# A change to a kernel

A Trainium2 kernel in raw Bass. Each change is traced through the code before it is run; then its result is given, and at the end why.

## The inputs

From the reference program:

~~~python
kernel_name = 'mk_early_fusion_d1_tok_img4096_r4_e81023'
~~~

The reference program's inputs, by name, type and shape:

~~~text
x: float32 [16, 128, 64, 2]
txt: float32 [16, 32, 1024]
L0_tok_log_dt: float32 [128]
L0_tok_B: float32 [128, 64, 2]
L0_tok_inv_A_real: float32 [128, 64]
L0_tok_A_imag: float32 [128, 64]
L0_attn_Wq: float32 [1024, 1024]
L0_attn_Wk: float32 [1024, 256]
L0_attn_Wv: float32 [1024, 256]
L0_attn_Wo: float32 [1024, 1024]
L0_ffn_weight: float32 [1024, 1024]
L0_ffn_bias: float32 [1024]
L0_ffn_gate_w: float32 [8, 1024]
L0_ffn_in_channel_scale: float32 [8, 1024]
L0_ffn_out_channel_scale: float32 [8, 1024]
~~~

## The kernel

This version passes the check below. Parts that the changes do not touch are left out, as marked.

~~~python
import concourse.bass as bass
from concourse import mybir
from contextlib import ExitStack
import numpy as np
F32 = mybir.dt.float32
F16 = mybir.dt.float16
BF16 = mybir.dt.bfloat16
I32 = mybir.dt.int32
ALU = mybir.AluOpType
ACT = mybir.ActivationFunctionType
AX = mybir.AxisListType
P = 128
HEADS = 128
CH = 16
MODES = 64
LEN = 1024
JL = 128
IH = LEN // JL
ROUND = 12582912.0
TURN = 6.283184
HC = 8
def s4d_block(nc, par_d, xr_d, xi_d, digit_d, phase_d, h_d):
    with ExitStack() as ctx:
        def sb(name, shape, dt=F32):
            return ctx.enter_context(nc.sbuf_tensor(name, shape, dt))
        def sem(name):
            return ctx.enter_context(nc.semaphore(name))
        par = sb("s4_par", [P, 5, HEADS])
        xr = sb("s4_xr", [P, HEADS, CH])
# ... lines 30 to 42 stand in the diff
        low = sb("s4_low", [P, HEADS, JL])
        whole = sb("s4_whole", [P, HC, JL])
        ang = sb("s4_ang", [P, 2, HC, JL])
        lowp = sb("s4_lowp", [P, 2, HC, JL])
        g1 = sb("s4_g1", [P, 2, HC, IH, CH])
        g2 = sb("s4_g2", [P, 2, HC, IH, CH])
        ptmp = g1[:, :, :, :, :].rearrange("p s h i c -> p (s h i c)").rearrange("p (a h i) -> p a h i", a=2, i=IH)
        pang = g2[:, :, :, :, :].rearrange("p s h i c -> p (s h i c)").rearrange("p (a h i) -> p a h i", a=2, i=IH)
        hall = sb("s4_hall", [P, IH * CH, HEADS])
        ps = [[ctx.enter_context(nc.psum_tensor(f"s4_ps{s}{b}", [P, 4, P], F32)) for b in range(2)] for s in range(2)]
        loaded, loaded_x = sem("s4_loaded"), sem("s4_loaded_x")
        chain = sem("s4_chain")
# ... lines 55 to 72 stand in the diff
            sp.dma_start(digit[:, :], digit_d).then_inc(loaded, 16)
# ... lines 74 to 85 stand in the diff
            def link(ins):
                done[0] += 1
                ins.then_inc(chain, 1)
# ... lines 89 to 96 stand in the diff
                link(v.scalar_tensor_tensor(a, b, -0.693145751953125, a, ALU.mult, ALU.add))
                link(v.scalar_tensor_tensor(a, b, -1.42860682030941723e-6, a, ALU.mult, ALU.add))
                link(v.tensor_scalar(c, a, 1.0 / 5040, None, ALU.mult))
                for k in (720, 120, 24, 6, 2, 1):
# ... lines 101 to 115 stand in the diff
            link(v.tensor_scalar(turns[:, :], t[3], -1.0, None, ALU.mult))
            def fraction(out, y, shift):
                link(v.tensor_scalar(out, y, shift, ROUND, ALU.add, ALU.add))
                return v.scalar_tensor_tensor(out, out, ROUND, y, ALU.subtract, ALU.subtract)
            fraction(t[4], turns[:, :], 0.0).then_inc(trig_in, 1)
            fraction(t[5], turns[:, :], 0.25).then_inc(trig_in, 1)
            link(v.tensor_tensor(ptmp[:, 0, :, :], turns[:, :].unsqueeze(2).broadcast_to([P, HEADS, IH]),
# ... lines 123 to 130 stand in the diff
            dve.wait_ge(trig_out, 2)
            zr, zi, br, bi = t[8], t[9], par[:, 3, :], par[:, 4, :]
            link(v.tensor_tensor(zr, ez[:, :], t[5], ALU.mult))
            link(v.tensor_tensor(zi, ez[:, :], t[4], ALU.mult))
            link(v.tensor_scalar(zr, zr, 1.0, None, ALU.subtract))
            link(v.tensor_tensor(t[0], br, zr, ALU.mult))
            link(v.tensor_tensor(t[1], bi, zi, ALU.mult))
            link(v.tensor_tensor(t[10], t[0], t[1], ALU.subtract))
            link(v.tensor_tensor(t[0], br, zi, ALU.mult))
# ... lines 140 to 149 stand in the diff
            dve.wait_ge(trig_out, 4)
            dve.wait_ge(expo_out, 1)
            fr = t[8].unsqueeze(2).broadcast_to([P, HEADS, IH])
            fi = t[9].unsqueeze(2).broadcast_to([P, HEADS, IH])
            psin, pcos = pang[:, 0, :, :], pang[:, 1, :, :]
            link(v.tensor_tensor(psin, psin, pamp[:, :, :], ALU.mult))
            link(v.tensor_tensor(pcos, pcos, pamp[:, :, :], ALU.mult))
            a, b = ptmp[:, 0, :, :], ptmp[:, 1, :, :]
            link(v.tensor_tensor(a, pcos, fr, ALU.mult))
            link(v.tensor_tensor(b, psin, fi, ALU.mult))
            link(v.tensor_tensor(y1[0:MODES, :, :], a[0:MODES], b[0:MODES], ALU.subtract))
            link(v.tensor_tensor(y2[MODES:P, :, :], b[MODES:P], a[MODES:P], ALU.subtract))
            link(v.tensor_tensor(a, pcos, fi, ALU.mult))
            link(v.tensor_tensor(b, psin, fr, ALU.mult))
            link(v.tensor_tensor(a, a, b, ALU.add))
            link(v.tensor_scalar(y2[0:MODES, :, :], a[0:MODES], -1.0, None, ALU.mult))
# ... lines 166 to 205 stand in the diff
        def _(act):
# ... lines 207 to 241 stand in the diff
EPS = 1e-5
XS = 32.0
SHIFT = 4096.0
QKB = 5
A0, A1, BT = slice(0, 128), slice(128, 256), slice(256, 320)
FRONT = ["mean1", "var1", *(f"qk{j}{ab}" for j in (4, 0, 1, 2, 3) for ab in "ab"), "v01", "v2", "maxT"]
USES = ("atA00 atA01 atA10 atA11 atB o0 o1 mean1 o2 o3 o4 var1 o5 o6 o7 qk4a qk4b mean2 qk0a qk0b qk1a qk1b var2 "
# ... lines 249 to 252 left out
assert len(USES) % BANKS == 0
# ... lines 254 to 267 left out
def rest(nc, D, h_d, out_d):
    with ExitStack() as ctx:
        def sb(name, shape, dt=F32):
            return ctx.enter_context(nc.sbuf_tensor(name, shape, dt))
        def sem(name):
            return ctx.enter_context(nc.semaphore(name))
        wqk = sb("wqk", [P, 2, KB, QKB * 256], F16)
        wv = sb("wv", [P, 2, KB, 256], F16)
        wo = sb("wo", [P, 2, KB, DIM], F16)
        wf = sb("wf", [P, KB, DIM], F16)
        wg = sb("wg", [P, 2, KB, EXPERTS], F16)
        experts = sb("experts", [4 * EXPERTS, 2, DIM], F16)
        inv = sb("inv", [P, 8])
        fac = sb("fac", [P, 8])
        bias = sb("bias", [P, KB])
# ... lines 283 to 290 left out
        consts = sb("consts", [P, 8])
        weights_block(nc, D, locals())
        pairs_block(nc, D, h_d, out_d, locals())
def weights_block(nc, D, W):
    with ExitStack() as ctx:
        def sb(name, shape, dt=F32):
            return ctx.enter_context(nc.sbuf_tensor(name, shape, dt))
# ... lines 298 to 304 stand in the diff
        mx = sb("wl_largest", [P, 8])
        mxa = sb("wl_largest_all", [P, 8])
        scale = sb("scale", [P, 8])
        ehi = sb("ehi", [4 * EXPERTS, 2, DIM], F16)
# ... lines 309 to 324 stand in the diff
            sp.dma_start(emask[:, :], D["masks"]).then_inc(ld_c, 16)
# ... lines 326 to 337 stand in the diff
        def _(act):
            def hi(dst, src, k):
# ... lines 340 to 355 stand in the diff
            done = [0]
            def link(ins):
                done[0] += 1
                ins.then_inc(chain, 1)
                dve.wait_ge(chain, done[0])
            def largest(k, src, rows=slice(0, P)):
                return v.tensor_reduce(mx[rows, k:k + 1], src, AX.XY if len(src.shape) > 2 else AX.X, ALU.max, apply_absolute_value=True)
            def scales(cols):
                link(v.tensor_scalar(mxa[:, cols], mxa[:, cols], 1e-30, 1e30, ALU.max, ALU.min))
                link(v.tensor_scalar(inv[:, cols].bitcast(I32), mxa[:, cols].bitcast(I32), 0x7F800000, None, ALU.bitwise_and))
                v.tensor_scalar(scale[:, cols].bitcast(I32), inv[:, cols].bitcast(I32), -1.0, float(254 << 23), ALU.mult, ALU.add).then_inc(sc_ready, 1)
# ... lines 367 to 389 stand in the diff
            v.tensor_copy(W["identb"][:, :], emask[:, 0:P])
            v.tensor_copy(W["avg"][:, :], emask[:, P:2 * P])
# ... lines 392 to 403 stand in the diff
            for e in range(2):
# ... lines 405 to 418 stand in the diff
            pass
def pairs_block(nc, D, h_d, out_d, W):
    with ExitStack() as ctx:
        def sb(name, shape, dt=F32):
            return ctx.enter_context(nc.sbuf_tensor(name, shape, dt))
        def sem(name):
            return ctx.enter_context(nc.semaphore(name))
        wqk, wv, wo, wf, wg, experts, fac, bias = (W[n] for n in ("wqk", "wv", "wo", "wf", "wg", "experts", "fac", "bias"))
# ... lines 427 to 441 left out
        vv = sb("vv", [P, 2, 3, NKV, HD + 1], F16)
        att = sb("att", [P, 10, NKV, HD])
# ... lines 444 to 452 left out
        g1 = sb("g1_", [P, 3, 1])
# ... lines 454 to 457 left out
        sa = [ctx.enter_context(nc.psum_tensor(f"sa{b}", [P, 512], F32)) for b in range(3)]
        po = ctx.enter_context(nc.psum_tensor("po", [P, 512], F32))
        h_loaded, res_loaded, stored = sem("h_loaded"), sem("res_loaded"), sem("stored")
        stacked = [sem(f"stacked{j}") for j in range(QKB)]
        rows_loaded = sem("rows_loaded")
        pj_full = [sem(f"pj_full{b}") for b in range(BANKS)]
        pj_free = [sem(f"pj_free{b}") for b in range(BANKS)]
        sa_full = [sem(f"sa_full{b}") for b in range(3)]
        sa_free = [sem(f"sa_free{b}") for b in range(3)]
        po_full, po_free = sem("po_full"), sem("po_free")
        dchain, achain = {"front": sem("dchain_front"), "back": sem("dchain_back")}, {i: sem(f"achain{i}") for i in (1, 2)}
        init = sem("init")
        sum_ready, squared, rough, norm_ready, hi_made, x_ready = (
            {i: sem(f"{name}{i}") for i in (1, 2)} for name in ("sum_ready", "squared", "rough", "norm_ready", "hi_made", "x_ready"))
        rot_ready, rot_hi, rope_ready = sem("rot_ready"), sem("rot_hi"), sem("rope_ready")
        v_hi, qb_ready = sem("v_hi"), sem("qb_ready")
        split_hi, split_ready = ([sem(f"{name}{r}") for r in range(3)] for name in ("split_hi", "split_ready"))
        split_used = [sem("split_used0"), sem("split_used1"), po_full]
        at_hi = sem("at_hi")
        gexp_in, gexp_out, rout_ready = sem("gexp_in"), sem("gexp_out"), sem("rout_ready")
        y_hi, y_ready = sem("y_hi"), sem("y_ready")
        f_done = sem("f_done")
# ... lines 480 to 489 left out
        def steps(eng, program):
            program(Step(-1, back=False))
            with eng.Fori(0, NPAIR - 1) as p:
                program(Step(p))
            program(Step(NPAIR - 1, front=False))
        BB = [slice(256, 288), slice(288, 320)]
        AB = [A0, A1]
        @block.sync
        def _(sp):
            def step(s):
                p, q = s.p, s.q
                if s.front and s.back:
                    sp.wait_ge(y_ready, KB * p + CREDIT)
                if s.front:
                    sp.dma_start(xc[:, :, 0:256], h_d[q, :, :, :, :].rearrange("j i b h -> j i (b h)")).then_inc(h_loaded, 16)
                    sp.dma_start(xc[:, :, 256:320], D["txt"][q, :, :, :]).then_inc(h_loaded, 16)
                if s.back:
                    sp.wait_ge(stored, 16 * p + CREDIT)
                    sp.dma_start(h2[:, :, 0:256], h_d[p, :, :, :, :].rearrange("j i b h -> j i (b h)")).then_inc(res_loaded, 16)
                    sp.dma_start(h2[:, :, 256:320], D["txt"][p, :, :, :]).then_inc(res_loaded, 16)
                if s.front:
                    for n, j in enumerate((4, 0, 1, 2, 3)):
                        sp.wait_ge(rope_ready, QKB * q + n + 1)
                        parts = (0, 1, 0) if j == 4 else (0, 0, 1)
                        for g, hl in enumerate(parts):
                            for ab in range(2):
                                r = 32 * g + 16 * ab
                                dst = ks[r:r + 16, :, :] if j == 4 else qs[r:r + 16, 8 * j:8 * j + 8, :]
                                sp.dma_start(dst, rt[:, n % 2, ab, hl, :]).then_inc(stacked[n], 16)
                    read(sp, "maxT", s)
                    for hl in range(2):
                        sp.dma_start(qs[96 + hl:97 + hl, :, 0:256], mt[:, hl, 0:256]).then_inc(rows_loaded, 16)
                        for b in range(2):
                            sp.dma_start(qs[96 + hl:97 + hl, :, BB[b]].rearrange("p (k h) q -> p k h q", h=4),
                                         mt[0:NKV, hl, 256 + 128 * b:384 + 128 * b].rearrange("p (h q) -> p h q", h=4)).then_inc(rows_loaded, 16)
                if s.back:
                    sp.wait_ge(f_done, KB * (p + 1))
                    sp.dma_start(out_d[p, :, :, :], h2[:, :, :]).then_inc(stored, 16)
            steps(sp, step)
            sp.wait_ge(stored, 16 * NPAIR + CREDIT)
        @block.tensor
        def _(pe):
# ... lines 532 to 536 left out
            def split_product(out, w_hi, w_lo, x, cols=slice(0, T)):
                for k in range(KB):
                    mm(out, w_hi(k), x[:, 0, k, cols], start=(k == 0), stop=False)
                    mm(out, w_hi(k), x[:, 1, k, cols], start=False, stop=False)
                    last = mm(out, w_lo(k), x[:, 0, k, cols], start=False, stop=(k == KB - 1))
                return last
# ... lines 543 to 547 left out
            def step(s):
                p, q = s.p, s.q
                def scores(kv):
                    for b in range(2):
                        pe.wait_ge(sa_free[b], 16 * p + 8 + kv + CREDIT)
                        s_ = sa[b][:, :].rearrange("p (h q) -> p h q", h=4)
                        mm(s_, identb[:, :], maskK[:, 0:P].unsqueeze(1).broadcast_to([P, 4, P]), start=True, stop=False, skip_group_check=True)
                        mm(s_, ks[0:98, kv, AB[b]], qs[0:98, 4 * kv:4 * kv + 4, AB[b]],
# ... lines 556 to 560 left out
                    s_ = sa[2][:, 256:512].rearrange("p (b h q) -> p b h q", b=2, h=4)
                    mm(s_, identb[:, :], maskK[:, P:].rearrange("p (b q) -> p b q", b=2).unsqueeze(2).broadcast_to([P, 2, 4, 32]),
                       start=True, stop=False, skip_group_check=True)
                    mm(s_, ks[0:98, kv, 192:320], qs[0:98, 4 * kv:4 * kv + 4, BT].rearrange("p h (b q) -> p b h q", b=2),
                       start=False, stop=True, skip_group_check=True).then_inc(sa_full[2], 1)
                def values(kv):
                    pe.wait_ge(po_free, NKV * p + kv + CREDIT)
                    o = po[:, 0:330].rearrange("p (n d) -> p n d", n=10)
                    def weighted(n, terms):
                        for i, (sl, c, t) in enumerate(terms):
                            c = slice(c, c + 128)
                            mm(o[:, n, :], ph[:, 0, sl, c], vv[:, 0, t, kv, :], start=(i == 0), stop=False)
                            mm(o[:, n, :], ph[:, 0, sl, c], vv[:, 1, t, kv, :], start=False, stop=False)
                            last = mm(o[:, n, :], ph[:, 1, sl, c], vv[:, 0, t, kv, :], start=False, stop=(i == len(terms) - 1))
                        return last
                    for b in range(2):
                        pe.wait_ge(split_ready[b], NKV * p + kv + 1)
                        for h in range(4):
                            last = weighted(4 * b + h, [(b, 128 * h, b)])
                        last.then_inc(split_used[b], 1)
                    pe.wait_ge(split_ready[2], NKV * p + kv + 1)
                    for b in range(2):
                        last = weighted(8 + b, [(2, 128 * b, b), (2, 256 + 128 * b, 2)])
                    last.then_inc(po_full, 1)
                def attention():
# ... lines 586 to 592 left out
                    for kh in range(2):
                        for b in range(2):
                            ps, f = bank(f"atA{kh}{b}", s)
                            for h in range(4):
                                last = nc.tensor.transpose(ps[:, 128 * h:128 * h + 128], att[:, 4 * b + h, 4 * kh:4 * kh + 4, :].rearrange("p k d -> p (k d)"), ident[:, :])
                            last.then_inc(f, 1)
                    ps, f = bank("atB", s)
                    for kh in range(2):
                        for b in range(2):
                            last = nc.tensor.transpose(ps[:, 256 * kh + 128 * b:256 * kh + 128 * b + 128], att[:, 8 + b, 4 * kh:4 * kh + 4, :].rearrange("p k d -> p (k d)"), ident[:, :])
                    last.then_inc(f, 1)
                    read(pe, "atB", s)
                def o_product(m):
                    ps, f = bank(f"o{m}", s)
                    c = slice(128 * m, 128 * m + 128)
                    split_product(ps[:, 0:T], lambda k: wo[:, 0, k, c], lambda k: wo[:, 1, k, c], x2).then_inc(f, 1)
                def qk_product(j):
                    for a in range(2):
                        ps, f = bank(f"qk{j}{'ab'[a]}", s)
                        c = slice(256 * j + 128 * a, 256 * j + 128 * a + 128)
                        split_product(ps[:, 0:T], lambda k: wqk[:, 0, k, c], lambda k: wqk[:, 1, k, c], x1).then_inc(f, 1)
                def v_product(t):
# ... lines 615 to 618 left out
                    cols = (A0, A1, slice(192, 320))[t]
                    o = ps[:, 256 * (t % 2):256 * (t % 2) + 256]
                    for k in range(KB):
                        mm(o, x1[:, 0, k, cols], wv[:, 0, k, :], start=(k == 0), stop=False)
                        mm(o, x1[:, 0, k, cols], wv[:, 1, k, :], start=False, stop=False)
                        last = mm(o, x1[:, 1, k, cols], wv[:, 0, k, :], start=False, stop=(k == KB - 1))
                    if t >= 1:
                        last.then_inc(f, 1)
                def maxima_scores(kv):
# ... lines 628 to 632 left out
                    for b in range(2):
# ... lines 634 to 636 left out
                        for h in range(4):
                            last = mm(s[:, h, :], qs[0:96, 4 * kv + h, AB[b]], ks[0:96, kv, AB[b]], start=False, stop=(h == 3), skip_group_check=True)
                        last.then_inc(sa_full[b], 1)
# ... lines 640 to 642 left out
                    for b in range(2):
                        texts = qb[0:96, b, 4 * kv:4 * kv + 4, :].rearrange("p h q -> p (h q)")
                        mm(s[:, b, 0:128], texts, ks[0:96, kv, AB[b]], start=True, stop=False, skip_group_check=True)
                        last = mm(s[:, b, 128:160], texts, ks[0:96, kv, BB[b]], start=False, stop=(b == 1), skip_group_check=True)
                    last.then_inc(sa_full[2], 1)
                def maxima_by_head():
# ... lines 649 to 653 left out
                    for b in range(2):
                        last = nc.tensor.transpose(ps[0:NKV, 256 + 128 * b:384 + 128 * b], mxb[:, b, :], ident[:, :])
                    last.then_inc(f, 1)
                def gate_logits():
                    pe.wait_ge(x_ready[2], p + 1)
                    ps, f = bank("gate", s)
                    for t, cols in enumerate((A0, A1, BT)):
                        n = 64 if t == 2 else P
                        o = ps[0:n, 8 * t:8 * t + 8]
                        for k in range(KB):
                            mm(o, x2[:, 0, k, cols], wg[:, 0, k, :], start=(k == 0), stop=False)
                            mm(o, x2[:, 0, k, cols], wg[:, 1, k, :], start=False, stop=False)
                            last = mm(o, x2[:, 1, k, cols], wg[:, 0, k, :], start=False, stop=(k == KB - 1))
                    last.then_inc(f, 1)
                def routing_by_expert():
# ... lines 669 to 671 left out
                    for t, cols in enumerate((A0, A1, BT)):
                        n = 64 if t == 2 else P
                        last = nc.tensor.transpose(pt[:, cols], rr[0:n, t, :, :].rearrange("p a e -> p (a e)"), ident16[0:n, 0:n])
                    last.then_inc(f, 1)
                    read(pe, "routT", s)
                def in_scale(m):
                    ps, f = bank(f"in{m}", s)
                    mm(ps[:, 0:T], experts[:, 0, 128 * m:128 * m + 128], rT[:, :], start=True, stop=True).then_inc(f, 1)
                def ffn_product(m):
                    c = slice(128 * m, 128 * m + 128)
                    ps, f = bank(f"os{m}", s)
                    mm(ps[:, 0:T], experts[:, 1, c], rT[:, :], start=True, stop=True).then_inc(f, 1)
                    ps, f = bank(f"f{m}", s)
                    if m == 0:
                        pe.wait_ge(y_ready, KB * (p + 1) + CREDIT)
                    for k in range(KB):
                        mm(ps[:, 0:T], wf[:, k, c], x2[:, 0, k, :], start=(k == 0), stop=False)
                        last = mm(ps[:, 0:T], wf[:, k, c], x2[:, 1, k, :], start=False, stop=(k == KB - 1))
                    last.then_inc(f, 1)
# ... lines 691 to 740 left out
        def _(act):
            A = nc.scalar.activation
            nc.scalar.preload_act_table_set("natural_log_exp_and_others")
            def step(s):
# ... lines 745 to 748 left out
                def rough_rstd(i, pair):
                    ps = full(act, f"var{i}", s)
                    A(rstd[:, :], ps[:, 0:T], ACT.Ln, bias=consts[:, 0:1]).then_inc(achain[i], 1)
                    act.wait_ge(achain[i], pair + 1)
                    A(rstd[:, :], rstd[:, :], ACT.Exp, scale=-0.5).then_inc(rough[i], 1)
# ... lines 754 to 763 left out
                def v_high(t):
                    ps = full(act, "v01" if t < 2 else "v2", s)
                    A(vv[:, 0, t, :, 0:HD], ps[:, 256 * (t % 2):256 * (t % 2) + 256].rearrange("p (k d) -> p k d", k=NKV),
                      ACT.Copy, scale=1.0 / XS).then_inc(v_hi, 1)
# ... lines 768 to 770 left out
                def attention():
                    for kv in range(NKV):
                        for r in range(3):
# ... lines 774 to 776 left out
                            A(pf[:, r, :], sa[r][:, :], ACT.Exp, scale=fac[:, 0:1]).then_inc(sa_free[r], 1)
# ... lines 778 to 807 left out
                if s.back:
                    act.wait_ge(gexp_in, p + 1)
                    A(gl[:, :, :], gl[:, :, :], ACT.Exp, scale=fac[:, 2:3]).then_inc(gexp_out, 1)
# ... lines 811 to 820 left out
                if s.back:
                    for m in range(KB):
# ... lines 823 to 825 left out
                        A(os_[:, m % 2, :], ps[:, 0:T], ACT.Copy, scale=fac[:, 3:4]).then_inc(free(f"os{m}"), 1)
            steps(act, step)
        @block.gpsimd
        def _(pool):
            g = nc.gpsimd
            for s in (*pj_free, *sa_free, po_free, stored, y_ready, *stacked):
                pool.sem_inc(s, CREDIT)
# ... lines 833 to 835 left out
            g.memset(vv[:, 0, :, :, HD:HD + 1], 1.0).then_inc(init, 1)
            with pool.Fori(0, NPAIR) as p:
                for kv in range(NKV):
                    pool.wait_ge(split_hi[2], NKV * p + kv + 1)
                    g.tensor_tensor(ph[:, 1, 2, :], pf[:, 2, :], ph[:, 0, 2, :], ALU.subtract).then_inc(split_ready[2], 1)
        @block.vector
        def _(dve):
# ... lines 843 to 845 left out
            def step(s):
                p, q = s.p, s.q
                n_own = {"front": 0, "back": 0}
                def own(part, ins):
                    n_own[part] += 1
                    ins.then_inc(dchain[part], 1)
# ... lines 852 to 871 left out
                def low(i, pair, x, dst):
# ... lines 873 to 894 left out
                def v_low(t):
                    ps = full(dve, "v01" if t < 2 else "v2", s)
                    dve.wait_ge(v_hi, 3 * q + (2 if t < 2 else 3))
                    lo = v.scalar_tensor_tensor(vv[:, 1, t, :, 0:HD], ps[:, 256 * (t % 2):256 * (t % 2) + 256].rearrange("p (k d) -> p k d", k=NKV),
# ... lines 899 to 907 left out
                def maxima_split():
# ... lines 909 to 912 left out
                    for rows, cols in areas:
                        lo = v.scalar_tensor_tensor(mt[0:rows, 1, cols], ps[0:rows, cols], -1.0 / SHIFT, mt[0:rows, 0, cols], ALU.mult, ALU.subtract)
# ... lines 915 to 920 left out
                def attention():
# ... lines 922 to 939 left out
                    for kh in range(2):
                        lo = v.tensor_tensor(x2[:, 1, 4 * kh:4 * kh + 4, BT].rearrange("p h (b q) -> p b h q", b=2),
# ... lines 942 to 1046 left out
def fusion_kernel(nc, D, out_d):
    h_d = nc.dram_tensor("tok_result", (NPAIR, P, IH, 2, HEADS), F32, kind="Internal").ap()
    s4d_block(nc, D["par"], D["xr"], D["xi"], D["digit"], D["phase"], h_d)
    rest(nc, D, h_d, out_d)
def kernel(x, txt, L0_tok_log_dt, L0_tok_B, L0_tok_inv_A_real, L0_tok_A_imag, L0_attn_Wq, L0_attn_Wk, L0_attn_Wv,
# ... lines 1052 to 1056 left out
    def blocks(w, rows=None):
# ... lines 1058 to 1061 left out
    wq, wk, wv, wo, wf, wb, wg, ics, ocs = (np.asarray(a) for a in (
        L0_attn_Wq, L0_attn_Wk, L0_attn_Wv, L0_attn_Wo, L0_ffn_weight, L0_ffn_bias, L0_ffn_gate_w,
        L0_ffn_in_channel_scale, L0_ffn_out_channel_scale))
    arrays = {}
    arrays["par"] = np.stack([np.tile(log_dt, (P, 1)), twice(inv_a.T), twice(a_im.T), twice(B[..., 0].T), twice(B[..., 1].T)], 1)
# ... lines 1067 to 1070 left out
    cols = ((8 * j + h) * HD + 2 * i + a).reshape(-1)
# ... lines 1072 to 1080 left out
    arrays["digit"] = np.tile(np.concatenate([np.arange(JL), JL * np.arange(IH)]).astype(np.float32), (P, 1))
    phase = np.zeros((P, 4), np.float32)
# ... lines 1083 to 1086 left out
    ang = np.repeat(inv_freq, 8)[:, None] * pos[None]
# ... lines 1088 to 1102 left out
    feed, D = {}, {}
# ... lines 1104 to 1106 left out
        D[name] = nc.dram_tensor(f"in_{name}", value.shape, F32, kind="ExternalInput").ap()
# ... lines 1108 to 1114 left out
~~~

## The check

Each version is built for the chip and then run in the instruction-level simulator with its race detector on. The run must end, and the outputs must be finite and agree with the reference within bounds. A version can fail by a data race, a semaphore race, a deadlock, NaN or inf, wrong values, a read of memory that it has not written, or a refusal by the build. The simulator fills memory that was never written with NaN and refuses most reads of bytes that still belong to an earlier tile. The race detector takes semaphore waits and drains, with what follows from them, as order. Queue order serves between TensorE's matmuls and transposes, except in the row-tile case below; on another engine it does not order a compute instruction's write after an earlier compute instruction's read, whatever the distance. It also counts as data races, when nothing orders them, two engines on one PSUM bank and 32-partition quadrant, reads included; two matmuls from different row tiles of one tiling mode into one bank and quadrant; and two Pool instructions in which different Q7 cores both read or both write the same 16 partitions, the cores being counted from each operand's start partition. A wait on an engine's compute instruction covers its earlier compute instructions. Most reads of SBUF or PSUM bytes last written under another tensor's name are refused, padding included.

## Change 1, to the kernel above

~~~diff
--- before.py
+++ after.py
@@ -30,13 +30,13 @@
         xi = sb("s4_xi", [P, HEADS, CH])
         digit = sb("s4_digit", [P, JL + IH])
         phase = sb("s4_phase", [P, 4])
-        dt_ = sb("s4_dt", [P, HEADS])
-        ea = sb("s4_ea", [P, HEADS])
+        dtea = sb("s4_dtea", [P, 2, HEADS])
+        dt_, ea = dtea[:, 0, :], dtea[:, 1, :]
         decay = sb("s4_decay", [P, HEADS])
         turns = sb("s4_turns", [P, HEADS])
         ez = sb("s4_ez", [P, HEADS])
         small = sb("s4_small", [P, 12, HEADS])
-        smalli = sb("s4_smalli", [P, HEADS], I32)
+        smalli = sb("s4_smalli", [P, 2, HEADS], I32)
         pamp = sb("s4_pamp", [P, HEADS, IH])
         y1 = sb("s4_y1", [P, HEADS, IH])
         y2 = sb("s4_y2", [P, HEADS, IH])
@@ -55,18 +55,14 @@
         expo_in, expo_out = sem("s4_expo_in"), sem("s4_expo_out")
         low_amp = sem("s4_low_amp")
         trig_in, trig_out = sem("s4_trig_in"), sem("s4_trig_out")
-        chunk_step = sem("s4_chunk_step")
-        y_ready = sem("s4_y_ready")
-        ang_in, ang_out = sem("s4_ang_in"), sem("s4_ang_out")
-        gi_ready = sem("s4_gi_ready")
-        ps_full = [[sem(f"s4_ps_full{s}{b}") for b in range(2)] for s in range(2)]
-        ops_free = [ps_full[s][1] for s in range(2)]
-        copied = [sem("s4_copied_vector"), sem("s4_copied_scalar")]
+        y_ready, low_product = sem("s4_y_ready"), sem("s4_low_product")
+        whole_ready, ang_rounded, ang_in, ang_out = sem("s4_whole_ready"), sem("s4_ang_rounded"), sem("s4_ang_in"), sem("s4_ang_out")
+        gr_ready, gi_ready, g_ready, low_ready = sem("s4_gr_ready"), sem("s4_gi_ready"), sem("s4_g_ready"), sem("s4_low_ready")
+        multiplied, copied = sem("s4_multiplied"), sem("s4_copied")
         stored = sem("s4_stored")
         block = ctx.enter_context(nc.Block())
         NCHUNK = HEADS // HC
-        def copy_out(copy, q, s, b):
-            copy(hall[:, :, bass.ds(q * HC + 4 * b, 4)], ps[s][b][:, :, :].rearrange("p h c -> p c h")).then_inc(copied[b], 1)
+        FREE = 2
         @block.sync
         def _(sp):
             sp.dma_start(par[:, :, :], par_d).then_inc(loaded, 16)
@@ -74,12 +70,13 @@
             sp.dma_start(phase[:, :], phase_d).then_inc(loaded, 16)
             sp.dma_start(xr[:, :, :], xr_d).then_inc(loaded_x, 16)
             sp.dma_start(xi[:, :, :], xi_d).then_inc(loaded_x, 16)
-            sp.wait_ge(copied[0], NCHUNK + 1)
-            sp.wait_ge(copied[1], NCHUNK + 1)
-            for pr in range(CH // 2):
-                for b in range(2):
-                    sp.dma_start(h_d[pr, :, :, b, :], hall[:, 2 * pr + b:IH * CH:CH, :]).then_inc(stored, 16)
-            sp.wait_ge(stored, 16 * CH)
+            for half in range(2):
+                sp.wait_ge(copied, NCHUNK // 2 * (half + 1) + FREE)
+                heads = slice(HEADS // 2 * half, HEADS // 2 * (half + 1))
+                for pr in range(CH // 2):
+                    for b in range(2):
+                        sp.dma_start(h_d[pr, :, :, b, heads], hall[:, 2 * pr + b:IH * CH:CH, heads]).then_inc(stored, 16)
+            sp.wait_ge(stored, 2 * 16 * CH)
         @block.vector
         def _(dve):
             done = [0]
@@ -89,8 +86,8 @@
                 dve.wait_ge(chain, done[0])
             v = nc.vector
             t = [small[:, k, :] for k in range(12)]
-            def exact_exp(out, x):
-                a, b, c = t[0], t[1], t[2]
+            def exact_exp(out, x, n):
+                a, b, c = (small[:, n * k:n * k + n, :] for k in range(3))
                 link(v.tensor_scalar(a, x, 88.0, -87.0, ALU.min, ALU.max))
                 link(v.tensor_scalar(b, a, 1.4426950408889634, ROUND, ALU.mult, ALU.add))
                 link(v.tensor_scalar(b, b, ROUND, None, ALU.subtract))
@@ -101,15 +98,14 @@
                     link(v.scalar_tensor_tensor(c, c, 1.0 / k, a, ALU.add, ALU.mult))
                 link(v.tensor_scalar(c, c, 1.0, None, ALU.add))
                 link(v.tensor_scalar(b, b, 127.0, 8388608.0, ALU.add, ALU.mult))
-                link(v.tensor_copy(smalli[:, :], b))
-                link(v.tensor_tensor(out, c, smalli[:, :].bitcast(F32), ALU.mult))
+                link(v.tensor_copy(smalli[:, 0:n, :], b))
+                link(v.tensor_tensor(out, c, smalli[:, 0:n, :].bitcast(F32), ALU.mult))
             dve.wait_ge(loaded, 48)
-            exact_exp(dt_[:, :], par[:, 0, :])
-            exact_exp(ea[:, :], par[:, 1, :])
-            link(v.scalar_tensor_tensor(decay[:, :], ea[:, :], -1.0, dt_[:, :], ALU.mult, ALU.mult))
+            exact_exp(dtea[:, :, :], par[:, 0:2, :], 2)
+            link(v.scalar_tensor_tensor(decay[:, :], ea, -1.0, dt_, ALU.mult, ALU.mult))
             v.tensor_tensor(pamp[:, :, :], decay[:, :].unsqueeze(2).broadcast_to([P, HEADS, IH]),
                             digit[:, JL:].unsqueeze(1).broadcast_to([P, HEADS, IH]), ALU.mult).then_inc(expo_in, 1)
-            link(v.tensor_tensor(turns[:, :], par[:, 2, :], dt_[:, :], ALU.mult))
+            link(v.tensor_tensor(turns[:, :], par[:, 2, :], dt_, ALU.mult))
             link(v.tensor_scalar(turns[:, :], turns[:, :], float(1 / (2 * np.pi)), None, ALU.mult))
             link(v.tensor_scalar(t[3], turns[:, :], ROUND, None, ALU.add))
             link(v.scalar_tensor_tensor(t[3], t[3], ROUND, turns[:, :], ALU.subtract, ALU.subtract))
@@ -123,8 +119,8 @@
                                  digit[:, JL:].unsqueeze(1).broadcast_to([P, HEADS, IH]), ALU.mult))
             fraction(pang[:, 0, :, :], ptmp[:, 0, :, :], 0.0).then_inc(trig_in, 1)
             fraction(pang[:, 1, :, :], ptmp[:, 0, :, :], 0.25).then_inc(trig_in, 1)
-            exact_exp(ez[:, :], decay[:, :])
-            link(v.tensor_tensor(t[6], ea[:, :], ea[:, :], ALU.mult))
+            exact_exp(ez[:, :].unsqueeze(1), decay[:, :].unsqueeze(1), 1)
+            link(v.tensor_tensor(t[6], ea, ea, ALU.mult))
             link(v.tensor_tensor(t[7], par[:, 2, :], par[:, 2, :], ALU.mult))
             link(v.tensor_tensor(t[6], t[6], t[7], ALU.add))
             link(v.reciprocal(t[6], t[6]))
@@ -140,10 +136,10 @@
             link(v.tensor_tensor(t[1], bi, zr, ALU.mult))
             link(v.tensor_tensor(t[11], t[0], t[1], ALU.add))
             link(v.tensor_tensor(t[0], t[11], par[:, 2, :], ALU.mult))
-            link(v.tensor_tensor(t[1], t[10], ea[:, :], ALU.mult))
+            link(v.tensor_tensor(t[1], t[10], ea, ALU.mult))
             link(v.tensor_tensor(t[0], t[0], t[1], ALU.subtract))
             link(v.scalar_tensor_tensor(t[8], t[0], 2.0, t[6], ALU.mult, ALU.mult))
-            link(v.tensor_tensor(t[0], t[11], ea[:, :], ALU.mult))
+            link(v.tensor_tensor(t[0], t[11], ea, ALU.mult))
             link(v.tensor_tensor(t[1], t[10], par[:, 2, :], ALU.mult))
             link(v.tensor_tensor(t[0], t[0], t[1], ALU.add))
             link(v.scalar_tensor_tensor(t[9], t[0], -2.0, t[6], ALU.mult, ALU.mult))
@@ -166,40 +162,48 @@
             v.tensor_scalar(y1[MODES:P, :, :], a[MODES:P], -1.0, None, ALU.mult).then_inc(y_ready, 1)
             dve.wait_ge(y_ready, 1)
             dve.wait_ge(loaded_x, 32)
-            with dve.Fori(0, NCHUNK // 2) as it:
-                steps = [0]
-                def step(ins):
-                    steps[0] += 1
-                    ins.then_inc(chunk_step, 1)
-                    dve.wait_ge(chunk_step, 10 * it + steps[0])
+            def angle(q, s):
+                dve.wait_ge(whole_ready, q + 1)
+                dve.wait_ge(low_ready, q + 1)
+                v.tensor_scalar(ang[:, s], whole[:, :, :], phase[:, 0:1], ROUND, ALU.add, ALU.add).then_inc(ang_rounded, 1)
+                dve.wait_ge(ang_rounded, q + 1)
+                v.scalar_tensor_tensor(ang[:, s], ang[:, s], ROUND, whole[:, :, :], ALU.subtract, ALU.subtract).then_inc(ang_in, 1)
+            def operands(q, s):
+                hs = bass.ds(q * HC, HC)
+                dve.wait_ge(multiplied, q + 1)
+                v.tensor_tensor(g1[:, s], xr[:, hs, :].unsqueeze(2).broadcast_to([P, HC, IH, CH]),
+                                y1[:, hs, :].unsqueeze(3).broadcast_to([P, HC, IH, CH]), ALU.mult).then_inc(gr_ready, 1)
+                dve.wait_ge(gr_ready, q + 1)
+                dve.wait_ge(gi_ready, q + 1)
+                v.tensor_tensor(g1[:, s], g1[:, s], g2[:, s], ALU.add).then_inc(g_ready, 1)
+                dve.wait_ge(ang_out, q + 1)
+                v.tensor_tensor(lowp[:, s], low[:, hs, :], ang[:, s], ALU.mult).then_inc(low_ready, 1)
+            angle(0, 0)
+            with dve.Fori(0, NCHUNK // 2 - 1) as it:
                 for s in range(2):
-                    q = 2 * it + s
-                    hs = bass.ds(q * HC, HC)
-                    step(v.tensor_tensor(whole[:, :, :], turns[:, hs].unsqueeze(2).broadcast_to([P, HC, JL]),
-                                         digit[:, 0:JL].unsqueeze(1).broadcast_to([P, HC, JL]), ALU.mult))
-                    step(v.tensor_scalar(ang[:, s], whole[:, :, :], phase[:, 0:1], ROUND, ALU.add, ALU.add))
-                    v.scalar_tensor_tensor(ang[:, s], ang[:, s], ROUND, whole[:, :, :], ALU.subtract, ALU.subtract).then_inc(ang_in, 1)
-                    dve.wait_ge(ops_free[s], it + 1)
-                    step(v.tensor_tensor(g1[:, s], xr[:, hs, :].unsqueeze(2).broadcast_to([P, HC, IH, CH]),
-                                         y1[:, hs, :].unsqueeze(3).broadcast_to([P, HC, IH, CH]), ALU.mult))
-                    dve.wait_ge(gi_ready, q + 1)
-                    step(v.tensor_tensor(g1[:, s], g1[:, s], g2[:, s], ALU.add))
-                    dve.wait_ge(ang_out, q + 1)
-                    step(v.tensor_tensor(lowp[:, s], low[:, hs, :], ang[:, s], ALU.mult))
-                    dve.wait_ge(ps_full[s][0], it + 1)
-                    copy_out(v.tensor_copy, q, s, 0)
-                assert steps[0] == 10
+                    angle(2 * it + s + 1, 1 - s)
+                    operands(2 * it + s, s)
+            angle(NCHUNK - 1, 1)
+            for s in range(2):
+                operands(NCHUNK - 2 + s, s)
         @block.gpsimd
         def _(pool):
-            for s in (*ops_free, *copied):
-                pool.sem_inc(s, 1)
+            for s in (ang_in, g_ready, low_ready, multiplied, copied):
+                pool.sem_inc(s, FREE)
+            pool.wait_ge(expo_in, 1)
+            half = slice(HEADS // 2, HEADS)
+            nc.gpsimd.tensor_tensor(low[:, half, :], decay[:, half].unsqueeze(2).broadcast_to([P, HEADS // 2, JL]),
+                                    digit[:, 0:JL].unsqueeze(1).broadcast_to([P, HEADS // 2, JL]), ALU.mult).then_inc(low_product, 1)
             pool.wait_ge(y_ready, 1)
             pool.wait_ge(loaded_x, 32)
             with pool.Fori(0, NCHUNK // 2) as it:
                 for s in range(2):
                     q = 2 * it + s
                     hs = bass.ds(q * HC, HC)
-                    pool.wait_ge(ops_free[s], it + 1)
+                    pool.wait_ge(ang_in, q + FREE)
+                    nc.gpsimd.tensor_tensor(whole[:, :, :], turns[:, hs].unsqueeze(2).broadcast_to([P, HC, JL]),
+                                            digit[:, 0:JL].unsqueeze(1).broadcast_to([P, HC, JL]), ALU.mult).then_inc(whole_ready, 1)
+                    pool.wait_ge(g_ready, q + 1)
                     nc.gpsimd.tensor_tensor(g2[:, s], xi[:, hs, :].unsqueeze(2).broadcast_to([P, HC, IH, CH]),
                                             y2[:, hs, :].unsqueeze(3).broadcast_to([P, HC, IH, CH]), ALU.mult).then_inc(gi_ready, 1)
         @block.scalar
@@ -207,35 +211,48 @@
             s_ = nc.scalar
             act.wait_ge(expo_in, 1)
             s_.activation(pamp[:, :, :], pamp[:, :, :], ACT.Exp).then_inc(expo_out, 1)
-            with act.Fori(0, HEADS // 4) as it:
-                for k in range(4):
-                    s_.activation(low[:, bass.ds(4 * it + k, 1), :], digit[:, 0:JL].unsqueeze(1), ACT.Exp,
-                                  scale=decay[:, bass.ds(4 * it + k, 1)]).then_inc(low_amp, 1)
+            def low_amplitudes(first, heads):
+                with act.Fori(first // 4, (first + heads) // 4) as it:
+                    for k in range(4):
+                        s_.activation(low[:, bass.ds(4 * it + k, 1), :], digit[:, 0:JL].unsqueeze(1), ACT.Exp,
+                                      scale=decay[:, bass.ds(4 * it + k, 1)]).then_inc(low_amp, 1)
+            low_amplitudes(0, HEADS // 4)
             act.wait_ge(trig_in, 4)
             for k, tile in enumerate((small[:, 4, :], small[:, 5, :], pang[:, 0, :, :], pang[:, 1, :, :])):
                 if k % 2:
                     s_.activation(tile, tile, ACT.Sin, scale=-TURN, bias=phase[:, 3:4]).then_inc(trig_out, 1)
                 else:
                     s_.activation(tile, tile, ACT.Sin, scale=-TURN).then_inc(trig_out, 1)
-            with act.Fori(0, NCHUNK // 2) as it:
+            low_amplitudes(HEADS // 4, HEADS // 4)
+            act.wait_ge(low_product, 1)
+            s_.activation(low[:, HEADS // 2:, :], low[:, HEADS // 2:, :], ACT.Exp).then_inc(low_amp, 1)
+            def sines(q, s):
+                act.wait_ge(ang_in, q + 1 + FREE)
+                s_.activation(ang[:, s], ang[:, s], ACT.Sin, scale=-TURN, bias=phase[:, 1:2]).then_inc(ang_out, 1)
+            def copy_out(q, s):
+                act.wait_ge(multiplied, q + 1 + FREE)
+                for b in range(2):
+                    last = s_.copy(hall[:, :, bass.ds(q * HC + 4 * b, 4)], ps[s][b][:, :, :].rearrange("p h c -> p c h"))
+                last.then_inc(copied, 1)
+            sines(0, 0)
+            with act.Fori(0, NCHUNK // 2 - 1) as it:
                 for s in range(2):
-                    q = 2 * it + s
-                    act.wait_ge(ang_in, q + 1)
-                    s_.activation(ang[:, s], ang[:, s], ACT.Sin, scale=-TURN, bias=phase[:, 1:2]).then_inc(ang_out, 1)
-                    act.wait_ge(ps_full[s][1], it + 2)
-                    copy_out(s_.copy, q, s, 1)
+                    sines(2 * it + s + 1, 1 - s)
+                    copy_out(2 * it + s, s)
+            sines(NCHUNK - 1, 1)
+            for s in range(2):
+                copy_out(NCHUNK - 2 + s, s)
         @block.tensor
         def _(pe):
             with pe.Fori(0, NCHUNK // 2) as it:
                 for s in range(2):
                     q = 2 * it + s
-                    pe.wait_ge(chunk_step, 10 * it + 5 * s + 5)
-                    for b in range(2):
-                        pe.wait_ge(copied[b], q + 1)
-                        for k in range(4):
-                            last = nc.tensor.matmul(ps[s][b][:, k, :], lowp[:, s, 4 * b + k, :],
-                                                    g1[:, s, 4 * b + k].rearrange("p i c -> p (i c)"), start=True, stop=True)
-                        last.then_inc(ps_full[s][b], 1)
+                    pe.wait_ge(low_ready, q + 1 + FREE)
+                    pe.wait_ge(copied, q + 1)
+                    for k in range(HC):
+                        last = nc.tensor.matmul(ps[s][k // 4][:, k % 4, :], lowp[:, s, k, :],
+                                                g1[:, s, k].rearrange("p i c -> p (i c)"), start=True, stop=True)
+                    last.then_inc(multiplied, 1)
 DIM, T, NPAIR, KB = 1024, 320, 8, 8
 NQ, NKV, HD = 32, 8, 32
 EXPERTS = 8
@@ -298,7 +315,8 @@
         def sem(name):
             return ctx.enter_context(nc.semaphore(name))
         raw = sb("raw", [P, KB, 1024])
-        raw2 = sb("raw2", [P, KB, 1024])
+        rawkv = sb("rawkv", [P, KB, 512])
+        rawo = sb("rawo", [P, KB, 1024])
         rawg = sb("rawg", [P, KB, EXPERTS])
         rawe = sb("rawe", [4 * EXPERTS, 2, DIM])
         emask = sb("emask", [P, 4 * P + 32 + 64])
@@ -309,16 +327,19 @@
         elo = sb("elo", [4 * EXPERTS, 2, DIM], F16)
         wqk, wv, wo, wf, wg, experts, inv, fac = (W[n] for n in ("wqk", "wv", "wo", "wf", "wg", "experts", "inv", "fac"))
         consts = W["consts"]
-        ld_c, ld_a, ld_b, ld_e = sem("wl_const"), sem("wl_raw"), sem("wl_raw2"), sem("wl_experts")
+        ld_c, ld_kv, ld_o, ld_f, ld_e = (sem(f"wl_{name}") for name in ("const", "wkv", "wo", "wf", "experts"))
+        ld_q = [sem("wl_wq0"), sem("wl_wq1")]
+        mxq = sb("wl_largest_q", [P, 2])
         chain, mx_ready, all_ready = sem("wl_chain"), sem("wl_mx"), sem("wl_all")
         sc_ready, hi_ready, lo_ready, sign_ready = sem("wl_scale"), sem("wl_hi"), sem("wl_lo"), sem("wl_sign")
         block = ctx.enter_context(nc.Block())
-        raw_t = {"q": (raw, 1024), "k": (raw2, 256), "v": (raw2, 256), "o": (raw, 1024)}
         @block.sync
         def _(sp):
-            sp.dma_start(raw[:, :, :], D["wq"]).then_inc(ld_a, 16)
-            sp.dma_start(raw2[:, :, 0:256], D["wk"]).then_inc(ld_b, 16)
-            sp.dma_start(raw2[:, :, 256:512], D["wv"]).then_inc(ld_b, 16)
+            for half in range(2):
+                blocks = slice(KB // 2 * half, KB // 2 * (half + 1))
+                sp.dma_start(raw[:, blocks, :], D["wq"][:, blocks, :]).then_inc(ld_q[half], 16)
+            sp.dma_start(rawkv[:, :, 0:256], D["wk"]).then_inc(ld_kv, 16)
+            sp.dma_start(rawkv[:, :, 256:512], D["wv"]).then_inc(ld_kv, 16)
             sp.dma_start(rawg[:, :, :], D["wg"]).then_inc(ld_e, 16)
             sp.dma_start(rawe[:, :, :], D["we"]).then_inc(ld_e, 16)
             sp.dma_start(consts[:, :], D["consts"]).then_inc(ld_e, 16)
@@ -326,12 +347,12 @@
             sp.dma_start(W["cosT"][:, :], D["cos"]).then_inc(ld_c, 16)
             sp.dma_start(W["sinT"][:, :], D["sin"]).then_inc(ld_c, 16)
             sp.dma_start(W["bias"][:, :], D["bias"]).then_inc(ld_c, 16)
-            sp.wait_ge(lo_ready, 3)
-            sp.dma_start(raw[:, :, :], D["wo"]).then_inc(ld_a, 16)
-            sp.dma_start(raw2[:, :, :], D["wf"]).then_inc(ld_b, 16)
+            sp.dma_start(rawo[:, :, :], D["wo"]).then_inc(ld_o, 16)
+            sp.wait_ge(lo_ready, 1)
+            sp.dma_start(raw[:, :, :], D["wf"]).then_inc(ld_f, 16)
         @block.gpsimd
         def _(pool):
-            for n, cols in ((1, slice(0, 3)), (2, slice(4, 7)), (3, slice(3, 4))):
+            for n, cols in ((1, slice(0, 1)), (2, slice(1, 3)), (3, slice(4, 7)), (4, slice(3, 4))):
                 pool.wait_ge(mx_ready, n)
                 nc.gpsimd.partition_all_reduce(mxa[:, cols], mx[:, cols], P, bass.bass_isa.ReduceOp.max).then_inc(all_ready, 1)
         @block.scalar
@@ -340,16 +361,17 @@
                 nc.scalar.activation(dst, src, ACT.Copy, scale=scale[:, k:k + 1]).then_inc(hi_ready, 1)
             act.wait_ge(sc_ready, 1)
             hi(wqk[:, 0, :, 0:1024], raw[:, :, :], 0)
-            hi(wqk[:, 0, :, 1024:1280], raw2[:, :, 0:256], 1)
-            hi(wv[:, 0], raw2[:, :, 256:512], 2)
             act.wait_ge(sc_ready, 2)
+            hi(wqk[:, 0, :, 1024:1280], rawkv[:, :, 0:256], 1)
+            hi(wv[:, 0], rawkv[:, :, 256:512], 2)
+            act.wait_ge(sc_ready, 3)
             hi(wg[:, 0], rawg[:, :, :], 4)
             for e in range(2):
                 nc.scalar.activation(ehi[:, e], rawe[:, e], ACT.Copy, scale=scale[0:32, 5 + e:6 + e]).then_inc(hi_ready, 1)
-            act.wait_ge(ld_b, 48)
-            nc.scalar.activation(wf[:, :, :], raw2[:, :, :], ACT.Sign).then_inc(sign_ready, 1)
-            act.wait_ge(sc_ready, 3)
-            hi(wo[:, 0], raw[:, :, :], 3)
+            act.wait_ge(sc_ready, 4)
+            hi(wo[:, 0], rawo[:, :, :], 3)
+            act.wait_ge(ld_f, 16)
+            nc.scalar.activation(wf[:, :, :], raw[:, :, :], ACT.Sign).then_inc(sign_ready, 1)
         @block.vector
         def _(dve):
             v = nc.vector
@@ -367,23 +389,21 @@
             def lo(dst, src, hi_, k, rows=slice(0, P)):
                 return v.scalar_tensor_tensor(dst, src, scale[rows, k:k + 1], hi_, ALU.mult, ALU.subtract)
             link(v.memset(mx[:, :], 0.0))
-            dve.wait_ge(ld_a, 16)
-            link(largest(0, raw[:, :, :]))
-            dve.wait_ge(ld_b, 32)
-            link(largest(1, raw2[:, :, 0:256]))
-            largest(2, raw2[:, :, 256:512]).then_inc(mx_ready, 1)
+            for half in range(2):
+                dve.wait_ge(ld_q[half], 16)
+                link(v.tensor_reduce(mxq[:, half:half + 1], raw[:, KB // 2 * half:KB // 2 * (half + 1), :], AX.XY, ALU.max, apply_absolute_value=True))
+            v.tensor_reduce(mx[:, 0:1], mxq[:, :], AX.X, ALU.max).then_inc(mx_ready, 1)
+            dve.wait_ge(ld_kv, 32)
+            link(largest(1, rawkv[:, :, 0:256]))
+            largest(2, rawkv[:, :, 256:512]).then_inc(mx_ready, 1)
+            dve.wait_ge(all_ready, 1)
+            scales(slice(0, 1))
+            dve.wait_ge(all_ready, 2)
+            scales(slice(1, 3))
             dve.wait_ge(ld_e, 48)
             link(largest(4, rawg[:, :, :]))
             link(largest(5, rawe[:, 0], slice(0, 32)))
             largest(6, rawe[:, 1], slice(0, 32)).then_inc(mx_ready, 1)
-            dve.wait_ge(all_ready, 1)
-            scales(slice(0, 3))
-            dve.wait_ge(all_ready, 2)
-            scales(slice(4, 7))
-            dve.wait_ge(sc_ready, 2)
-            link(v.tensor_scalar(fac[:, 0:1], inv[:, 0:1], inv[:, 1:2], float(HD ** -0.5), ALU.mult, ALU.mult))
-            link(v.tensor_scalar(fac[:, 2:3], inv[:, 4:5], 1.0 / XS, None, ALU.mult))
-            link(v.tensor_scalar(fac[:, 3:4], inv[:, 5:6], inv[:, 6:7], 1.0 / XS, ALU.mult, ALU.mult))
             dve.wait_ge(ld_c, 64)
             v.tensor_copy(W["ident"][:, :], emask[:, 0:P])
             v.tensor_copy(W["ident16"][:, :], emask[:, 0:P])
@@ -392,12 +412,24 @@
             v.tensor_copy(W["maskA"][:, :], emask[:, 2 * P:3 * P])
             v.tensor_copy(W["maskB"][:, :], emask[:, 3 * P:3 * P + 32])
             v.tensor_copy(W["maskK"][:, :], emask[:, 3 * P + 32:])
+            dve.wait_ge(all_ready, 3)
+            scales(slice(4, 7))
+            dve.wait_ge(sc_ready, 3)
+            link(v.tensor_scalar(fac[:, 0:1], inv[:, 0:1], inv[:, 1:2], float(HD ** -0.5), ALU.mult, ALU.mult))
+            link(v.tensor_scalar(fac[:, 2:3], inv[:, 4:5], 1.0 / XS, None, ALU.mult))
+            link(v.tensor_scalar(fac[:, 3:4], inv[:, 5:6], inv[:, 6:7], 1.0 / XS, ALU.mult, ALU.mult))
             dve.wait_ge(hi_ready, 1)
             lo(wqk[:, 1, :, 0:1024], raw[:, :, :], wqk[:, 0, :, 0:1024], 0).then_inc(lo_ready, 1)
+            dve.wait_ge(ld_o, 16)
+            largest(3, rawo[:, :, :]).then_inc(mx_ready, 1)
             dve.wait_ge(hi_ready, 2)
-            lo(wqk[:, 1, :, 1024:1280], raw2[:, :, 0:256], wqk[:, 0, :, 1024:1280], 1).then_inc(lo_ready, 1)
+            lo(wqk[:, 1, :, 1024:1280], rawkv[:, :, 0:256], wqk[:, 0, :, 1024:1280], 1).then_inc(lo_ready, 1)
+            dve.wait_ge(all_ready, 4)
+            scales(slice(3, 4))
             dve.wait_ge(hi_ready, 3)
-            lo(wv[:, 1], raw2[:, :, 256:512], wv[:, 0], 2).then_inc(lo_ready, 1)
+            lo(wv[:, 1], rawkv[:, :, 256:512], wv[:, 0], 2).then_inc(lo_ready, 1)
+            dve.wait_ge(sc_ready, 4)
+            link(v.tensor_scalar(fac[:, 1:2], inv[:, 2:3], inv[:, 3:4], None, ALU.mult))
             dve.wait_ge(hi_ready, 4)
             link(lo(wg[:, 1], rawg[:, :, :], wg[:, 0], 4))
             dve.wait_ge(hi_ready, 6)
@@ -405,14 +437,8 @@
                 link(lo(elo[:, e], rawe[:, e], ehi[:, e], 5 + e, slice(0, 32)))
             link(v.tensor_scalar(elo[:, :, :], elo[:, :, :], consts[0:32, 2:3], None, ALU.mult))
             link(v.scalar_tensor_tensor(experts[:, :, :], ehi[:, :, :], consts[0:32, 1:2], elo[:, :, :], ALU.mult, ALU.add))
-            dve.wait_ge(ld_a, 32)
-            largest(3, raw[:, :, :]).then_inc(mx_ready, 1)
-            dve.wait_ge(all_ready, 3)
-            scales(slice(3, 4))
-            dve.wait_ge(sc_ready, 3)
-            link(v.tensor_scalar(fac[:, 1:2], inv[:, 2:3], inv[:, 3:4], None, ALU.mult))
             dve.wait_ge(hi_ready, 7)
-            link(lo(wo[:, 1], raw[:, :, :], wo[:, 0], 3))
+            link(lo(wo[:, 1], rawo[:, :, :], wo[:, 0], 3))
             dve.wait_ge(sign_ready, 1)
         @block.tensor
         def _(pe):
~~~

### Trace

1. Hunks in order.
- Tiles: `dt_` and `ea` become the two planes of `dtea`; `smalli` doubles.
- Semaphores: `chunk_step`, `ps_full`, `ops_free` and the split `copied` go; `whole_ready`, `ang_rounded`, `gr_ready`, `g_ready`, `low_ready`, `multiplied`, one `copied` and `low_product` come, with `FREE = 2`.
- Sync: `hall` is stored in two head halves.
- Vector: `exact_exp` takes `n`; the chunk loop becomes `angle`/`operands`, skewed by one chunk.
- Pool: credits, the product for `low[:, 64:]`, `whole`.
- Scalar: `low` in three parts, `sines`/`copy_out`. Tensor: eight matmuls per chunk.
- Weights: `raw2` becomes `rawkv` and `rawo`, `mxq` is new, `wq` loads in halves, `wf` loads into `raw`, counts are renumbered.

2. `exact_exp(..., 2)`: `small[:, n*k:n*k+n, :]` gives planes 0-1, 2-3, 4-5. Is anything live in t[3..5]? Their first writes come later, each op being linked through `chain`. With n=1, for `ez`, the planes are 0, 1, 2, so t[4] and t[5], then held by ScalarE, are untouched. Shapes agree: `par[:, 0:2, :]`, a, b, c, `smalli[:, 0:2, :]` and `dtea` are all [P,2,128].

3. Space in s4d, in bytes: par 2560, xr+xi 16384, digit 544, phase 16, dtea 1024, decay+turns+ez 1536, small 6144, smalli 1024, pamp+y1+y2 12288, low 65536, whole 4096, ang 8192, lowp 8192, g1+g2 16384, hall 65536. The total is 209456. The Trainium skill gives about 208 KiB usable, so about 3,400 remain; the growth is 512.

4. Credits. Pool adds 2 to `ang_in, g_ready, low_ready, multiplied, copied`. Could another engine's increment come first and pass a wait? DVE's first `ang_in` increment follows `whole_ready >= 1`, which Pool raises after the credits. `low_ready` follows that on DVE, PE's `multiplied` follows `low_ready >= 3`, ScalarE's `copied` follows `multiplied >= 3`. Each semaphore then has one incrementer after its credit, so no wait has two ways to be met.

5. `whole` has one buffer. Pool writes chunk q after `ang_in >= q+2`, which means q angles finished: q=0 needs only the credit, q=1 needs 3, q=15 needs 17. Both reads of chunk q-1 lie at or before the increment. DVE reads after `whole_ready >= q+1`.

6. `ang[:, s]`: `angle(q)` waits `low_ready >= q+1`. At q=0 and 1 the credit suffices. At q=2 it needs 3, so `operands(0)`'s read of `ang[:, 0]` is finished; q=15 needs 16, chunk 13's. ScalarE's in-place sine of chunk q-2 was awaited by `ang_out` inside those operands. The second angle op waits `ang_rounded >= q+1`, so its read-after-write is fenced.

7. `g1`, `lowp`, `g2`: `operands(q)` waits `multiplied >= q+1`, meaning matmuls of q-2 finished (q=2 needs 3, one chunk). The add waits `gr_ready` and `gi_ready`. Pool overwrites `g2[:, s]` after `g_ready >= q+1`, the add of q-2. For q=0 and 1 these bytes are `ptmp`/`pang`: DVE and Pool both wait `y_ready`, raised by the last DVE op on them, which also followed ScalarE's trig work. Both views are of the same named tensors.

8. PE waits `low_ready >= q+3`, which covers the add before it. It waits `copied >= q+1`, so the copy of q-2 freed `ps[s]`. ScalarE reads after `multiplied >= q+3`. Each `ps[s][b]` holds 4*128*4 = 2048 bytes, one bank, so PE on slot 1 and ScalarE on slot 0 meet in no bank. Eight independent `start=True` matmuls do not accumulate on each other.

9. Deadlock by hand. Pool: whole0, g2_0; DVE angle0; Pool whole1, g2_1 (`g_ready >= 2`); DVE angle1, operands0 (`ang_out >= 1` from `sines(0)`); PE 0; ScalarE sines1, copy0. Then angle2 (`low_ready` 3), operands1, angle3, operands2 with `multiplied >= 3` from PE 0. Whole3 follows g2_2, which needs `g_ready >= 3` from operands0. The loops run 7 trips: angles 1..14, operands and copies 0..13; the tails give 15, then 14 and 15. Slots match parity.

10. `low`: heads 0-31, then 32-63 (`Fori(8, 16)`), then Pool's product for 64-127 with an in-place Exp after `low_product`. Pool's operands `decay` and `digit` are ready at `expo_in`, which follows the linked decay and DVE's `loaded >= 48`. DVE reads `low` after `ang_out`, later on ScalarE than every Exp. The affine at zero bias gives the same product, so values hold.

11. `hall` stores: half 0 needs `copied >= 10`, eight chunks, heads 0-63; half 1 needs 18. ScalarE then writes heads 64 up, interleaved but disjoint bytes; the replaced code likewise had two engines writing alternate head groups of `hall`. The end count is 32 stores * 16 = 512 = `2 * 16 * CH`.

12. Weights space: wqk 40960, wv 8192, wo 32768, wf 16384, wg 256, experts 4096, raw 32768, rawkv 16384, rawo 32768, rawg 256, rawe 8192, emask 2432, ehi+elo 8192, eight small tiles 232: 203880. Lines 283-290 are left out, so the exact total cannot be formed; about 8,900 bytes remain for cos, sin, identities, avg and masks. Fp32 tables 320 wide with those masks would take about 5500.

13. Numbering. `mx_ready`: q, kv, experts, o; Pool's columns 0:1, 1:3, 4:7, 3:4 match. `sc_ready` 1..4 follow the same order, as do ScalarE's waits. `hi_ready`: wq 1, wk 2, wv 3, wg 4, experts 5-6, wo 7, matching DVE's waits. `mxq` halves are linked before the reduction, and their values are already absolute. `fac` reads `inv` columns after `sc_ready` 3 and 4.

14. `raw` reuse: `wf` arrives after `lo_ready >= 1`. That `lo` waited `hi_ready >= 1` and follows both maxima, so every `wq` reader is done. ScalarE signs after `ld_f >= 16`. `rawo` is read after `ld_o`, on ScalarE through `sc_ready >= 4`. DVE reaches `largest(3)` before waiting for `all_ready >= 4`, so nothing circles. `raw_t`, `ld_a` and `ld_b` have no remaining printed use.

15. No fault was found. The riskiest access is Pool's rewrite of single-buffered `whole`, closed by `pool.wait_ge(ang_in, q + FREE)`; the remaining doubt is the unseen weights tiles against the space limit. The forecast is a pass.

Verdict before the run: it passes the check (chance of passing: 85 in 100).

### Result

The version passed the check.

## Why change 1 passed

A near version failed with a semaphore race:

~~~text
SemaphoreRace: DVE (I-719) waits for semaphore $122 wl_wq >= 16, which can be met by SP (I-675) (incremented it to 16) and also by SP (I-676) (incremented it to 32): on hardware the wait may pass after either.
~~~

From that version to this one:

~~~diff
--- before.py
+++ after.py
@@ -328,5 +328,6 @@
         wqk, wv, wo, wf, wg, experts, inv, fac = (W[n] for n in ("wqk", "wv", "wo", "wf", "wg", "experts", "inv", "fac"))
         consts = W["consts"]
-        ld_c, ld_q, ld_kv, ld_o, ld_f, ld_e = (sem(f"wl_{name}") for name in ("const", "wq", "wkv", "wo", "wf", "experts"))
+        ld_c, ld_kv, ld_o, ld_f, ld_e = (sem(f"wl_{name}") for name in ("const", "wkv", "wo", "wf", "experts"))
+        ld_q = [sem("wl_wq0"), sem("wl_wq1")]
         mxq = sb("wl_largest_q", [P, 2])
         chain, mx_ready, all_ready = sem("wl_chain"), sem("wl_mx"), sem("wl_all")
@@ -337,5 +338,5 @@
             for half in range(2):
                 blocks = slice(KB // 2 * half, KB // 2 * (half + 1))
-                sp.dma_start(raw[:, blocks, :], D["wq"][:, blocks, :]).then_inc(ld_q, 16)
+                sp.dma_start(raw[:, blocks, :], D["wq"][:, blocks, :]).then_inc(ld_q[half], 16)
             sp.dma_start(rawkv[:, :, 0:256], D["wk"]).then_inc(ld_kv, 16)
             sp.dma_start(rawkv[:, :, 256:512], D["wv"]).then_inc(ld_kv, 16)
@@ -390,5 +391,5 @@
             link(v.memset(mx[:, :], 0.0))
             for half in range(2):
-                dve.wait_ge(ld_q, 16 * (half + 1))
+                dve.wait_ge(ld_q[half], 16)
                 link(v.tensor_reduce(mxq[:, half:half + 1], raw[:, KB // 2 * half:KB // 2 * (half + 1), :], AX.XY, ALU.max, apply_absolute_value=True))
             v.tensor_reduce(mx[:, 0:1], mxq[:, :], AX.X, ALU.max).then_inc(mx_ready, 1)
~~~

The place most likely to break is the split `wq` load. SP issues two DMAs back to back with nothing between them, and DVE reduces each half as it arrives. `ld_q = [sem("wl_wq0"), sem("wl_wq1")]`, with `.then_inc(ld_q[half], 16)` and `dve.wait_ge(ld_q[half], 16)`, gives each load its own count. Each wait can be met only by the load it guards.

In the near version both loads raised one `wl_wq`, and the first wait was for 16. The message names that wait (I-719) and both increments: I-675 to 16, I-676 to 32. The rule is in both the message and the Trainium skill. A DMA's 16 is made of separate engine completions, so two loads in flight on one semaphore can fill a count of 16 between them. DVE could then reduce blocks 0-3 before they had all landed (not run on a chip).

The other grouped loads stay sound because they wait for the full total: `ld_kv` 32, `ld_e` 48, `ld_c` 64. In the kernel before the change, `ld_a` at 16 was safe because the second load on it followed `sp.wait_ge(lo_ready, 3)`.

The chunk pipeline holds as well: `pool.wait_ge(ang_in, q + FREE)` keeps the single `whole` from being rewritten early.

The trace in hindsight. The forecast was right. Steps 4 to 9 carried it: the credits, the single `whole`, the slot reuse and the loop order, all of which recount correctly.

The gap is an omission. Step 1 says "`wq` loads in halves" and step 13 checks `mxq`, but no step quotes `ld_q` or asks whether the two loads share a semaphore. Step 4 asks that question of the five credited semaphores alone.

Steps 12 and 15 left the weights space open because lines 283-290 are left out. The pass settles that the build fits.

To carry over. When a change splits one load into several that are in flight together and waits for each part, check that each part has its own semaphore; a shared one is safe only with a wait for the full total or with the later load held back.
